# A change to a kernel

A Trainium2 kernel in raw Bass. Each change is traced through the code before it is run; then its result is given, and at the end why.

## The inputs

From the reference program:

~~~python
kernel_name = 'mk_xattn_ffn_d1_seqx_r8_b68cb5'
~~~

The reference program's inputs, by name, type and shape:

~~~text
x: float32 [8, 256, 128]
ctx_1024: float32 [8, 256, 128]
L0_xattn_W_Q: float32 [128, 128]
L0_xattn_W_K: float32 [128, 128]
L0_xattn_W_V: float32 [128, 128]
L0_xattn_W_O: float32 [128, 128]
L0_ffn_Wr: float32 [128, 8]
L0_ffn_br: float32 [8]
L0_ffn_W1: float32 [8, 128, 256]
L0_ffn_b1: float32 [8, 256]
L0_ffn_W2: float32 [8, 256, 128]
L0_ffn_b2: float32 [8, 128]
~~~

## The kernel

This version passes the check below. Parts that the changes do not touch are left out, as marked.

~~~python
from contextlib import ExitStack
import concourse.bass as bass
from concourse import mybir
F32 = mybir.dt.float32
F32R = mybir.dt.float32r
BF16 = mybir.dt.bfloat16
U32 = mybir.dt.uint32
I32 = mybir.dt.int32
ALU = mybir.AluOpType
ACT = mybir.ActivationFunctionType
AX = mybir.AxisListType
# ... lines 12 to 19 stand in the diff
    H, DH = 8, D // 8
    E = br.shape[0]
    HID = 2 * D
    TT = S // P
    NT = B * TT
    HC = HID // P
    PAIRS = H // 2
    UNITS = TT * TT
    HQ = H * P
    BANK = 512
    SCALE = float(DH) ** -0.5
    ROW = D + 1
# ... lines 32 to 39 left out
    BUFS, Y_BUFS, H_BUFS = 6, 6, 3
    with ExitStack() as stack:
        def sb(name, shape, dt=F32):
            return stack.enter_context(nc.sbuf_tensor(name, shape, dt))
        def ps(name, shape, dt=F32):
            return stack.enter_context(nc.psum_tensor(name, shape, dt))
        def sem(name):
            return stack.enter_context(nc.semaphore(name))
        ident = sb("ident", [P, P])
        neg_ident = sb("neg_ident", [P, P], F32R)
        before = sb("before", [P, P], BF16)
# ... lines 51 to 57 left out
        neg_half = sb("neg_half", [P, 2 * B])
# ... lines 59 to 71 left out
        xn = sb("xn", [P, 3, TT, D])
        xnT = sb("xnT", [P, S])
        q_parts = sb("q_parts", [P, 2, S], F32R)
# ... lines 75 to 81 stand in the diff
        e_sb = sb("e_sb", [P, UNITS, HQ])
        half_sum = sb("half_sum", [P, HQ // 2])
        quarter_sum = sb("quarter_sum", [P, HQ // 4])
        e_sum = sb("e_sum", [P, UNITS, P])
        log_sum = sb("log_sum", [P, UNITS, P])
        e_rcp = sb("e_rcp", [P, UNITS, P])
        attn = sb("attn", [P, 2, TT, H, S])
        headsT = sb("headsT", [P, S])
# ... lines 90 to 97 stand in the diff
        xrow = sb("xrow", [P, NT, 2, ROW])
        x1T = sb("x1T", [P, S])
# ... lines 100 to 109 left out
        pos = sb("pos", [P, 2, NT], U32)
        xg = [nc.dram_tensor(f"xg{g}", (E * region[g], ROW), F32, kind="Internal").ap() for g in range(len(GROUPS))]
        ytok = nc.dram_tensor("ytok", (2 * B * S, D), F32, kind="Internal").ap()
# ... lines 113 to 146 left out
        score_ps = ps("score_ps", [P, 2, HQ])
        kv_ps = ps("kv_ps", [P, BANK])
        post_ps = ps("post_ps", [P, BANK])
        h_ps = ps("h_ps", [P, BANK])
        xy_ps = ps("xy_ps", [P, BANK])
# ... lines 152 to 155 left out
        const_step, neg_half_made, ids_placed = (
# ... lines 157 to 161 left out
        q_done, q_hi_made, q_lo_made = sem("q_done"), sem("q_hi_made"), sem("q_lo_made")
        k_done, k_hi_made, k_lo_made = sem("k_done"), sem("k_hi_made"), sem("k_lo_made")
        q_spilled, k_spilled, k_spilled2 = sem("q_spilled"), sem("k_spilled"), sem("k_spilled2")
        k_stack_in, q_stack_in = [sem("k_stack_in0"), sem("k_stack_in1")], [sem("q_stack_in0"), sem("q_stack_in1")]
        v_done, v_taken = sem("v_done"), sem("v_taken")
        scores_done, max_made, shifted, exp_made = (
            sem("scores_done"), sem("max_made"), sem("shifted"), sem("exp_made"))
        sum_step = sem("sum_step")
        sum_made = [sem(f"sum_made{u}") for u in range(UNITS)]
# ... lines 171 to 178 stand in the diff
        x1T_done, x1T_taken, logits_done, logits_made = (
            sem("x1T_done"), sem("x1T_taken"), sem("logits_done"), sem("logits_made"))
        router_step, chosen_made, rank_done, slot_made, slot_step, pos_made = (
            sem("router_step"), sem("chosen_made"), sem("rank_done"), sem("slot_made"), sem("slot_step"), sem("pos_made"))
        gap_made, count_made, table_step, where_made, skip_made = (
            sem("gap_made"), sem("count_made"), sem("table_step"), sem("where_made"), sem("skip_made"))
        filled = [sem(f"filled{g}") for g in range(len(GROUPS))]
        sent = [sem(f"sent{g}") for g in range(len(GROUPS))]
        xt_in, wb_in = [sem(f"xt_in{k}") for k in range(BUFS)], [sem(f"wb_in{k}") for k in range(BUFS)]
        xg_done, xgT_taken, h_done, relu_made, y_done, ids_made, y_made = (
# ... lines 189 to 193 left out
        def wait(eng, semaphore, n):
            if n > 0:
                eng.wait_ge(semaphore, n)
# ... lines 197 to 201 left out
        def last_of_group(n):
            g, at = group_at(n)
            return first_tile[g] + tiles[g] - 1
        def beats_in(i):
            start = sum(FFN_BEATS.get(j, 0) for j in range(i))
            return range(start, start + FFN_BEATS.get(i, 0))
        FREE = sum(FFN_BEATS.values())
# ... lines 209 to 220 stand in the diff
            return h_ps[:, 0:HC * P]
# ... lines 222 to 232 stand in the diff
            return sum(1 for k in range(n) if sum_by(k // UNITS, k % UNITS) == "pool")
        block = stack.enter_context(nc.Block())
        @block.sync
        def _(sp):
            def spill_k(b):
                sp.wait_ge(k_hi_made, b + 1)
                sp.wait_ge(k_lo_made, b + 1)
                for part, spilled in enumerate((k_spilled, k_spilled2)):
                    src = k_parts[:, part, :].bitcast(F32).unsqueeze(1).to_broadcast([P, 2, S])
# ... lines 242 to 246 left out
            def load_k_stack(b):
# ... lines 248 to 250 left out
                for copy in range(2):
                    src = k_scratch[b % 2, copy].rearrange("(j r) c s -> (r c) j s", r=2 * DH)
                    sp.dma_start(k_stack[64 * copy:64 * copy + 64, b % 2, :, :].bitcast(F32),
                                 src).then_inc(k_stack_in[b % 2], 16)
            def load_q_stack(b):
# ... lines 256 to 258 left out
                src = q_scratch[b % 2].rearrange("(j o d) c s -> o (d c) j s", o=2, d=DH)
# ... lines 260 to 287 left out
            def load_y(b):
                g = group_of[b]
                if b == GROUPS[g][0]:
                    upto_tile = first_tile[g] + tiles[g]
                    for k in range(Y_BUFS):
                        sp.wait_ge(y_sent[k], 16 * len(range(k, upto_tile, Y_BUFS)))
                wait(sp, out_made, b - 3)
                src = ytok.rearrange("(c t p) d -> c p t d", c=2, p=P)
                for c in range(2):
                    sp.dma_start(y_in[:, b % 4, c], src[c, :, TT * b:TT * b + TT, :]).then_inc(y_in_here[b % 4], 16)
# ... lines 298 to 305 stand in the diff
                    if u == 2:
                        load_k_stack(b + 2)
# ... lines 308 to 324 left out
            load_k_stack(1)
            load_q_stack(1)
# ... lines 327 to 333 stand in the diff
            for b in GROUPS[0]:
                load_y(b)
            for n in range(tiles[0] + 8, sum(tiles)):
                load_tile(n)
            for b in GROUPS[0]:
# ... lines 339 to 343 left out
            for k in range(4):
                sp.wait_ge(stored[k], 16 * len(range(k, B, 4)))
        @block.tensor
        def _(pe):
            def project_k(b):
                pe.wait_ge(ctx_in[b] if b < 2 else ctx_rest_in, 16)
# ... lines 350 to 356 stand in the diff
                nc.tensor.matmul(kv_ps[:, 0:S], neg_ident[:], k_parts[:, 0, :], start=False, stop=True,
                                 skip_group_check=True).then_inc(k_low_done, 1)
            def low_q(b):
                pe.wait_ge(q_hi_made, b + 1)
                nc.tensor.matmul(kv_ps[:, 0:S], neg_ident[:], q_parts[:, 0, :], start=False, stop=True,
                                 skip_group_check=True).then_inc(q_low_done, 1)
            def transpose_xn(b):
# ... lines 364 to 366 left out
                for t in range(TT):
                    mm = nc.tensor.transpose(kv_ps[:, t * P:(t + 1) * P], xn[:, b % 3, t, :], ident[:])
                mm.then_inc(xnT_done, 1)
            def project_q(b):
# ... lines 371 to 381 stand in the diff
                mm.then_inc(v_done, 1)
            def scores(b, u):
                n, kt, qt = UNITS * b + u, u // TT, u % TT
# ... lines 385 to 387 left out
                wait(pe, exp_made, n - 1)
                for j in range(PAIRS):
                    mm = nc.tensor.matmul(
# ... lines 391 to 394 left out
            def subtract_max(b, u):
                pe.wait_ge(max_made, UNITS * b + u + 1)
                m4 = shift_m[:, u % 2, :].unsqueeze(1).to_broadcast([P, BANK // P, P])
                for half in range(2):
                    mm = nc.tensor.matmul(score_ps[:, u % 2, half * BANK:(half + 1) * BANK], neg_ident[:], m4,
                                          start=False, stop=True, skip_group_check=True)
                mm.then_inc(shifted, 1)
            def head_sum(b, u):
# ... lines 403 to 416 stand in the diff
                pe.wait_ge(attn_made, UNITS * (b + 1))
                pe.wait_ge(v_taken, b + 1)
                wait(pe, slot_made, b)
                if b and group_end(b - 1):
                    pe.wait_ge(count_made, group_of[b - 1] + 1)
                for odd in range(2):
# ... lines 423 to 429 stand in the diff
            def project_out(b):
                pe.wait_ge(heads_taken, b + 1)
                for t in range(TT):
                    mm = nc.tensor.matmul(post_ps[:, t * P:(t + 1) * P], headsT[:, t * P:(t + 1) * P],
                                          w_qkvo[:, 3, :], start=True, stop=True)
                mm.then_inc(wo_done, 1)
            def transpose_x1(b):
                pe.wait_ge(x1_made, b + 1)
                pe.wait_ge(x1n_made, b + 1)
                for t in range(TT):
                    mm = nc.tensor.transpose(post_ps[:, t * P:(t + 1) * P], xrow[:, TT * b + t, 0, 0:D], ident[:])
                mm.then_inc(x1T_done, 1)
            def route(b):
                pe.wait_ge(x1T_taken, b + 1)
                for t in range(TT):
                    mm = nc.tensor.matmul(post_ps[:, t * E:(t + 1) * E], x1T[:, t * P:(t + 1) * P], wr_sb[:],
                                          start=True, stop=True)
                mm.then_inc(logits_done, 1)
            def rank(b):
                g = group_of[b]
                pe.wait_ge(chosen_made, b + 1)
                at, head = TT * b, TT * GROUPS[g][0]
                nc.tensor.matmul(post_ps[:, 32:32 + TT * E], before[:], chosen[:, at:at + TT, :].rearrange("p t e -> p (t e)"),
                                 start=True, stop=False, skip_group_check=True)
                for t in range(head, at):
                    nc.tensor.matmul(post_ps[:, 32:32 + TT * E], ones[:], chosen[:, t:t + 1, :].to_broadcast([P, TT, E]),
                                     start=False, stop=False, skip_group_check=True)
                nc.tensor.matmul(post_ps[:, 32 + E:32 + 2 * E], ones[:], chosen[:, at, :], start=False, stop=True,
                                 skip_group_check=True).then_inc(rank_done, 1)
                if group_end(b):
                    pe.wait_ge(slot_made, b + 1)
                    for t in range(head, at + TT):
                        mm = nc.tensor.matmul(post_ps[:, 64:64 + E], ones[:], chosen[:, t, :], start=(t == head),
                                              stop=(t == at + TT - 1), skip_group_check=True)
                    mm.then_inc(rank_done, 1)
            def transpose_tile(n):
                pe.wait_ge(xt_in[n % BUFS], 16 * (n // BUFS + 1))
                if roomy(n):
                    pe.wait_ge(exp_made, UNITS * B)
# ... lines 469 to 481 stand in the diff
                                          xgT[:, n % 3, :], start=True, stop=True)
                mm.then_inc(h_done, 1)
# ... lines 484 to 491 stand in the diff
                mm.then_inc(y_done, 1)
            def beat(n):
                last = last_of_group(n)
                if group_at(n)[1] == 0:
                    transpose_tile(n)
                    transpose_tile(n + 1)
                    expert_up(n)
                if n + 2 <= last:
                    transpose_tile(n + 2)
                if n + 1 <= last:
                    expert_up(n + 1)
                expert_down(n)
# ... lines 504 to 548 stand in the diff
            transpose_xn(0)
            project_q(0)
            project_k(1)
            transpose_xn(1)
            project_q(1)
# ... lines 554 to 563 stand in the diff
        @block.scalar
        def _(act):
            def take(dst, src, done, b, made):
                act.wait_ge(done, b + 1)
                nc.scalar.activation(dst, src, ACT.Copy).then_inc(made, 1)
            def normalise(dst, src, off, rstd, t):
                return nc.scalar.activation(dst, src, ACT.Identity, bias=off[:, t:t + 1], scale=rstd[:, t:t + 1])
            def make_xn(b):
                act.wait_ge(ln1_off_made, 1)
                wait(act, xnT_done, b - 2)
                for t in range(TT * b, TT * b + TT):
# ... lines 575 to 591 stand in the diff
                op.then_inc(x1n_made, 1)
            def take_k_lo(b):
                act.wait_ge(k_low_done, b - 1)
                nc.scalar.activation(k_parts[:, 1, :], kv_ps[:, 0:S], ACT.Copy).then_inc(k_lo_made, 1)
            def take_q_lo(b):
                act.wait_ge(q_low_done, b - 1)
                nc.scalar.activation(q_parts[:, 1, :], kv_ps[:, 0:S], ACT.Copy).then_inc(q_lo_made, 1)
            def take_k_hi(b):
                wait(act, k_spilled, 16 * b)
                wait(act, k_spilled2, 16 * b)
                take(k_parts[:, 0, :], kv_ps[:, 0:S], k_done, b, k_hi_made)
            def take_xnT(b):
                wait(act, q_done, b)
                take(xnT[:], kv_ps[:, 0:S], xnT_done, b, xnT_taken)
            def take_q_hi(b):
# ... lines 607 to 616 stand in the diff
                act.wait_ge(shifted, n + 1)
                wait(act, attn_made, n - 3)
                nc.scalar.activation(e_sb[:, u, :], score_ps[:, u % 2, :], ACT.Exp, scale=SCALE).then_inc(exp_made, 1)
# ... lines 620 to 639 stand in the diff
            def relu(n):
                act.wait_ge(h_done, n + 1)
                wait(act, y_done, n - H_BUFS + 1)
                for c in range(HC):
                    op = nc.scalar.activation(hT[:, n % H_BUFS, c, :], hidden(n)[:, c * P:(c + 1) * P], ACT.Relu,
                                              bias=wb[:, n % BUFS, B1_AT + c:B1_AT + c + 1])
                op.then_inc(relu_made, 1)
            def beat(n):
                last = last_of_group(n)
                if group_at(n)[1] == 0:
                    take_xgT(n)
                    take_xgT(n + 1)
                    relu(n)
                if n + 2 <= last:
                    take_xgT(n + 2)
                if n + 1 <= last:
                    relu(n + 1)
            def gates_exp(g):
                act.wait_ge(gap_made, GROUPS[g][-1] + 1)
                at = slice(TT * GROUPS[g][0], TT * GROUPS[g][-1] + TT)
                nc.scalar.activation(gap_exp[:, at], gap[:, at], ACT.Exp).then_inc(gap_exp_made, 1)
# ... lines 661 to 698 stand in the diff
            x_rows = x.rearrange("b (t p) d -> p (b t) d", p=P)
# ... lines 700 to 703 left out
            act.dma_start(br_sb[:], br.unsqueeze(0).to_broadcast([P, E])).then_inc(small_in, 16)
            take_k_hi(0)
            take_xnT(0)
            take_q_hi(0)
            take_k_hi(1)
            take_xnT(1)
# ... lines 710 to 716 stand in the diff
            for n in range(tiles[0], sum(tiles)):
                beat(n)
        @block.vector
        def _(dve):
# ... lines 721 to 736 left out
            def add_residual(b):
                dve.wait_ge(wo_done, b + 1)
                nc.vector.tensor_tensor(x1[:, TT * b:TT * b + TT, :].rearrange("p t d -> p (t d)"), post_ps[:, 0:S],
                                        x_all[:, TT * b:TT * b + TT, :].rearrange("p t d -> p (t d)"),
                                        ALU.add).then_inc(x1_made, 1)
            def ln2(b):
                dve.wait_ge(x1_made, b + 1)
                for t in range(TT):
                    op = nc.vector.bn_stats(ln2_stats[:, t, :], x1[:, TT * b + t, :])
                op.then_inc(ln2_step, 1)
                dve.wait_ge(ln2_step, 2 * b + 1)
                for t in range(TT):
# ... lines 749 to 754 stand in the diff
                nc.vector.tensor_tensor(q_parts[:, 1, :], kv_ps[:, 0:S], q_parts[:, 0, :].bitcast(F32),
                                        ALU.subtract).then_inc(q_lo_made, 1)
            def k_lo(b):
                wait(dve, k_spilled2, 16 * b)
# ... lines 759 to 765 left out
            def head_sum(b, u):
                if sum_by(b, u) != "dve":
                    return
                dve.wait_ge(exp_made, UNITS * b + u + 1)
                nc.vector.tensor_reduce(e_sum[:, u, :], e_sb[:, u, :].rearrange("p (h q) -> p q h", h=H),
                                        AX.X, ALU.add).then_inc(sum_made[u], 1)
            def normalize(b, u):
                kt, qt = u // TT, u % TT
                dve.wait_ge(rcp_made, UNITS * b + u + 1)
                if u == 0:
# ... lines 776 to 782 stand in the diff
                dve.wait_ge(logits_done, b + 1)
                nc.vector.tensor_tensor(logits[:], post_ps[:, 0:TT * E].rearrange("p (t e) -> p t e", e=E),
                                        br_sb[:].unsqueeze(1).to_broadcast([P, TT, E]), ALU.add).then_inc(logits_made, 1)
# ... lines 786 to 798 left out
                for c in range(2):
                    nc.vector.tensor_tensor(onehot[:, c], iota8[:].unsqueeze(1).to_broadcast([P, TT, E]),
                                            top2_at[:, c, :].unsqueeze(2).to_broadcast([P, TT, E]),
                                            ALU.is_equal).then_inc(router_step, 1)
# ... lines 803 to 813 stand in the diff
                dve.wait_ge(slot_step, 3 * b + 2)
                nc.vector.tensor_reduce(pos_f[:], slot_of[:], AX.X, ALU.add).then_inc(slot_step, 1)
                dve.wait_ge(slot_step, 3 * b + 3)
                nc.vector.tensor_copy(pos[:, :, TT * b:TT * b + TT], pos_f[:]).then_inc(pos_made, 1)
# ... lines 818 to 864 left out
            def give_y(n):
                g, at = group_at(n)
                if at == 0:
                    dve.wait_ge(skip_made, g + 1)
                wait(dve, y_sent[n % Y_BUFS], 16 * (n // Y_BUFS))
                dve.wait_ge(xt_in[n % BUFS], 16 * (n // BUFS + 1))
                nc.vector.tensor_tensor(ids[:, n % Y_BUFS:n % Y_BUFS + 1], xt[:, n % BUFS, D:D + 1].bitcast(U32), skip[g][:, at:at + 1],
                                        ALU.max).then_inc(ids_made, 1)
                dve.wait_ge(y_done, n + 1)
                nc.vector.tensor_tensor(y[:, n % Y_BUFS, :], y_ps(n), wb[:, n % BUFS, B2_AT:B2_AT + D], ALU.add).then_inc(y_made, 1)
# ... lines 875 to 882 left out
            def combine(b):
# ... lines 884 to 894 left out
                for t in range(TT):
                    at = TT * b + t
                    op = nc.vector.scalar_tensor_tensor(out=y_out[:, b % 4, t, :], in0=y_in[:, b % 4, 1, t, :],
                                                        scalar=gate2[:, at:at + 1], in1=with_y1[:, b % 2, t, :],
                                                        op0=ALU.mult, op1=ALU.add)
                op.then_inc(out_made, 1)
            def turn(n):
                b, u = divmod(n, UNITS)
# ... lines 903 to 922 stand in the diff
            dve.wait_ge(x0_in, 16)
# ... lines 924 to 926 left out
            nc.vector.memset(v_pad[:], 0.0).then_inc(v_zeroed, 1)
# ... lines 928 to 936 left out
            ln1(2 * TT, NT, 2)
# ... lines 938 to 944 stand in the diff
            make_gates(0)
            make_gates(1)
            for k, n in enumerate(range(tiles[0] + 8, sum(tiles))):
                if k % 2 == 0 and k // 2 < len(GROUPS[0]):
                    combine(GROUPS[0][k // 2])
# ... lines 950 to 953 left out
        def _(pool):
# ... lines 955 to 958 left out
            def head_sum(b, u):
                if sum_by(b, u) != "pool":
                    return
                at = 2 * pool_sums(UNITS * b + u)
                pool.wait_ge(exp_made, UNITS * b + u + 1)
                e = e_sb[:, u, :]
                nc.gpsimd.tensor_tensor(half_sum[:], e[:, 0:HQ // 2], e[:, HQ // 2:HQ], ALU.add).then_inc(sum_step, 1)
                pool.wait_ge(sum_step, at + 1)
                nc.gpsimd.tensor_tensor(quarter_sum[:], half_sum[:, 0:HQ // 4], half_sum[:, HQ // 4:HQ // 2],
                                        ALU.add).then_inc(sum_step, 1)
# ... lines 969 to 986 stand in the diff
                nc.gpsimd.indirect_dma_start(
                    ytok, bass.IndirectOffsetOnAxis(ap=ids[:, n % Y_BUFS:n % Y_BUFS + 1], axis=0), y[:, n % Y_BUFS, :], None,
# ... lines 989 to 1008 stand in the diff
            nc.gpsimd.memset(ones[:], 1.0).then_inc(const_step, 1)
            nc.gpsimd.memset(tri[:], 1.0).then_inc(const_step, 1)
            nc.gpsimd.memset(fill[:, 0:D], 0.0).then_inc(const_step, 1)
# ... lines 1012 to 1030 left out
            for e in range(E):
                nc.gpsimd.memset(iota8[:, e:e + 1], float(e))
                nc.gpsimd.memset(at_k[:, e:e + 1], float(e * P))
                for g in range(len(GROUPS)):
                    nc.gpsimd.memset(e_row[g][:, e:e + 1], float(e * region[g]))
            nc.gpsimd.iota(iota_tile[:], pattern=[[1, MAXT]], base=0, channel_multiplier=0,
                           allow_small_or_imprecise_dtypes=True)
# ... lines 1038 to 1044 stand in the diff
def kernel(x, ctx_1024, L0_xattn_W_Q, L0_xattn_W_K, L0_xattn_W_V, L0_xattn_W_O, L0_ffn_Wr, L0_ffn_br,
           L0_ffn_W1, L0_ffn_b1, L0_ffn_W2, L0_ffn_b2):
# ... lines 1047 to 1049 left out
    E, HID = L0_ffn_b1.shape
# ... lines 1051 to 1075 left out
~~~

## The check

Each version is built for the chip and then run in the instruction-level simulator with its race detector on. The run must end, and the outputs must be finite and agree with the reference within bounds. A version can fail by a data race, a semaphore race, a deadlock, NaN or inf, wrong values, a read of memory that it has not written, or a refusal by the build. The simulator fills memory that was never written with NaN and refuses most reads of bytes that still belong to an earlier tile.

## Change 1, to the kernel above

~~~diff
--- before.py
+++ after.py
@@ -12,8 +12,9 @@
 P = 128
 EPS = 1e-5
 GROUPS = ((0, 1, 2, 3), (4, 5, 6, 7))
-FFN_BEATS = {24: 1, 25: 1, 26: 1, 27: 1, 28: 1, 29: 1, 30: 1, 31: 1, 32: 2, 33: 2, 34: 2, 35: 2, 36: 3, 37: 2, 38: 2}
-HEAD_SUMS = (("pool", "pool", "pool", "pe"),) * 6 + (("pool", "pe", "pool", "pe"),) * 2
+FFN_BEATS = {25: 1, 26: 1, 27: 2, 28: 2, 29: 2, 30: 2, 31: 2, 32: 2, 33: 2, 34: 1, 35: 1, 36: 1, 37: 1, 38: 2, 39: 1}
+EARLY = 6
+HEAD_SUMS = (("pool", "pe", "pool", "pe"),) * EARLY + (("pool", "dve", "pool", "dve"),) * 2
 NOWHERE = 1 << 16
 def build(nc, x, ctx_t, w_attn, wr, br, w_experts, out):
     B, S, D = x.shape
@@ -75,7 +76,7 @@
         k_parts = sb("k_parts", [P, 2, S], F32R)
         k_stack = sb("k_stack", [P, 2, PAIRS, S], F32R)
         q_stack = sb("q_stack", [P, 2, PAIRS, 2, S], F32R)
-        v_pad = sb("v_pad", [P, 2, TT, H, 32])
+        v_pad = sb("v_pad", [P, 3, TT, H, 32])
         q_scratch = nc.dram_tensor("q_scratch", (2, P, 2, S), F32, kind="Internal").ap()
         k_scratch = nc.dram_tensor("k_scratch", (2, 2, P, 2, S), F32, kind="Internal").ap()
         shift_m = sb("shift_m", [P, 2, P], F32R)
@@ -90,8 +91,7 @@
         x1 = sb("x1", [P, NT, D])
         ln2_stats = sb("ln2_stats", [P, TT, 6])
         ln2_mv = sb("ln2_mv", [P, TT, 2])
-        ln2_log = sb("ln2_log", [P, TT])
-        eps = sb("eps", [P, 1])
+        ln2_var = sb("ln2_var", [P, TT])
         ln2_rstd = sb("ln2_rstd", [P, TT])
         ln2_neg = sb("ln2_neg", [P, TT])
         ln2_off = sb("ln2_off", [P, TT])
@@ -171,8 +171,8 @@
         log_made, rcp_made, attn_made = sem("log_made"), sem("rcp_made"), sem("attn_made")
         av_done, heads_taken, wo_done, x1_made = (
             sem("av_done"), sem("heads_taken"), sem("wo_done"), sem("x1_made"))
-        ln2_step, ln2_neg_made, ln2_log_made, ln2_rstd_made, x1n_made, xrow_made = (
-            sem("ln2_step"), sem("ln2_neg_made"), sem("ln2_log_made"), sem("ln2_rstd_made"), sem("x1n_made"), sem("xrow_made"))
+        ln2_step, ln2_var_made, ln2_neg_made, ln2_rstd_made, x1n_made, xrow_made = (
+            sem("ln2_step"), sem("ln2_var_made"), sem("ln2_neg_made"), sem("ln2_rstd_made"), sem("x1n_made"), sem("xrow_made"))
         ln1_off_step, ln1_off_made, ln2_off_made = (
             sem("ln1_off_step"), sem("ln1_off_made"), sem("ln2_off_made"))
         k_low_done, q_low_done = sem("k_low_done"), sem("q_low_done")
@@ -209,12 +209,14 @@
         assert FREE == tiles[0]
         def roomy(n):
             return n >= FREE
+        def mid_beat(i):
+            return beats_in(i)[0:1]
+        def late_beats(i):
+            return beats_in(i)[1:]
         def sum_by(b, u):
             return HEAD_SUMS[b][u]
-        def sum_ps(b, u):
-            if b < 6:
-                return xy_ps[:, 0:P]
-            return kv_ps[:, u // 2 * P:u // 2 * P + P]
+        def rcp_at(b, u):
+            return h_ps[:, 0:P] if b < EARLY else e_rcp[:, u, :]
         def hidden(n):
             if roomy(n) and n % 2:
                 return score_ps[:, 0, 0:HC * P]
@@ -222,11 +224,11 @@
         def xgT_ps(n):
             if roomy(n):
                 return score_ps[:, 1, n % 2 * BANK:n % 2 * BANK + P]
+            return kv_ps[:, 0:P]
+        def y_ps(n):
+            if roomy(n) and n % 2:
+                return score_ps[:, 0, BANK:BANK + P]
             return xy_ps[:, 0:P]
-        def y_ps(n):
-            if roomy(n):
-                return score_ps[:, 0, BANK:BANK + P] if n % 2 else xy_ps[:, 0:P]
-            return xy_ps[:, 256:256 + P]
         SLOTS = UNITS * B
         PERIODS = B + 2
         def pool_sums(n):
@@ -298,8 +300,13 @@
             def store(b):
                 sp.wait_ge(out_made, b + 1)
                 sp.dma_start(out[b].rearrange("(t p) d -> p t d", p=P), y_out[:, b % 4]).then_inc(stored[b % 4], 16)
+            def copy_rows(b):
+                sp.wait_ge(x1n_made, b + 1)
+                sp.dma_start(xrow[:, TT * b:TT * b + TT, 1, 0:D], xrow[:, TT * b:TT * b + TT, 0, 0:D]).then_inc(xrow_made, 16)
             def turn(n):
                 b, u = divmod(n, UNITS)
+                if u == 1 and 0 <= b - 2 < B:
+                    copy_rows(b - 2)
                 if b + 2 < B:
                     if u == 1:
                         spill_k(b + 2)
@@ -327,7 +334,7 @@
             sp.dma_start(ctxT[:, 2:B, :], ctx_t[2:B].rearrange("b d s -> d b s")).then_inc(ctx_rest_in, 16)
             for g in range(len(GROUPS)):
                 prefill(g)
-            for n in range(UNITS * PERIODS):
+            for n in range(UNITS * PERIODS + 1):
                 turn(n)
             for n in range(tiles[0], tiles[0] + 8):
                 load_tile(n)
@@ -350,7 +357,8 @@
                 if b == 1:
                     pe.wait_ge(q_hi_made, 1)
                     pe.wait_ge(q_lo_made, 1)
-                wait(pe, v_taken, b - 1)
+                if b > 1:
+                    pe.wait_ge(v_taken, b)
                 nc.tensor.matmul(kv_ps[:, 0:S], w_qkvo[:, 1, :], ctxT[:, b, :], start=True, stop=True).then_inc(k_done, 1)
             def low_k(b):
                 pe.wait_ge(k_hi_made, b + 1)
@@ -371,11 +379,9 @@
                 pe.wait_ge(xnT_taken, b + 1)
                 nc.tensor.matmul(kv_ps[:, 0:S], w_qkvo[:, 0, :], xnT[:], start=True, stop=True).then_inc(q_done, 1)
             def project_v(b):
-                pe.wait_ge(q_hi_made, min(b + 2, B))
-                pe.wait_ge(q_lo_made, min(b + 2, B))
+                pe.wait_ge(q_hi_made, max(b + 1, 2))
+                pe.wait_ge(q_lo_made, max(b + 1, 2))
                 wait(pe, v_taken, b)
-                if b == B - 1:
-                    pe.wait_ge(log_made, UNITS * b - 2)
                 for t in range(TT):
                     mm = nc.tensor.matmul(kv_ps[:, t * P:(t + 1) * P], ctxT[:, b, t * P:(t + 1) * P],
                                           w_qkvo[:, 2, :], start=True, stop=True)
@@ -403,14 +409,9 @@
                 if not 0 <= b < B or sum_by(b, u) != "pe":
                     return
                 pe.wait_ge(exp_made, UNITS * b + u + 1)
-                if b < 6:
-                    wait(pe, log_made, UNITS * (b - 1) + u + 1)
-                else:
-                    pe.wait_ge(v_taken, B if u == UNITS - 1 or b > 6 else B - 1)
-                    pe.wait_ge(q_lo_made, B)
-                    wait(pe, log_made, UNITS * b + u - 2)
+                wait(pe, log_made, UNITS * b + u - 1)
                 for h in range(H):
-                    mm = nc.tensor.matmul(sum_ps(b, u), ident[:], e_sb[:, u, h * P:(h + 1) * P],
+                    mm = nc.tensor.matmul(xy_ps[:, 0:P], ident[:], e_sb[:, u, h * P:(h + 1) * P],
                                           start=(h == 0), stop=(h == H - 1))
                 mm.then_inc(sum_made[u], 1)
             def attend_values(b):
@@ -423,7 +424,7 @@
                     for kt in range(TT):
                         for g in range(PAIRS):
                             h = 2 * g + odd
-                            mm = nc.tensor.matmul(post_ps[32 * g:32 * g + 32, 0:S], v_pad[:, b % 2, kt, h, :],
+                            mm = nc.tensor.matmul(post_ps[32 * g:32 * g + 32, 0:S], v_pad[:, b % 3, kt, h, :],
                                                   attn[:, b % 2, kt, h, :], start=(odd == 0 and kt == 0),
                                                   stop=(odd == 1 and kt == TT - 1))
                 mm.then_inc(av_done, 1)
@@ -469,13 +470,13 @@
                     pe.wait_ge(log_made, UNITS * B)
                     wait(pe, xgT_taken, n - 1)
                 else:
-                    wait(pe, log_made, UNITS * 6)
+                    pe.wait_ge(v_taken, B)
                     wait(pe, xgT_taken, n)
-                    wait(pe, y_made, n - 2)
                 nc.tensor.transpose(xgT_ps(n), xt[:, n % BUFS, 0:D], ident[:]).then_inc(xg_done, 1)
             def expert_up(n):
                 pe.wait_ge(wb_in[n % BUFS], 16 * (n // BUFS + 1))
                 pe.wait_ge(xgT_taken, n + 1)
+                pe.wait_ge(attn_made, UNITS * EARLY)
                 wait(pe, relu_made, n - 1 if roomy(n) and roomy(n - 1) else n)
                 for c in range(HC):
                     mm = nc.tensor.matmul(hidden(n)[:, c * P:(c + 1) * P], wb[:, n % BUFS, c * P:(c + 1) * P],
@@ -484,8 +485,7 @@
             def expert_down(n):
                 pe.wait_ge(relu_made, n + 1)
                 wait(pe, y_made, n - 1 if roomy(n) and roomy(n - 1) else n)
-                if not roomy(n):
-                    pe.wait_ge(xgT_taken, min(n + 2, last_of_group(n)) + 1)
+                pe.wait_ge(log_made, UNITS * EARLY)
                 for c in range(HC):
                     mm = nc.tensor.matmul(y_ps(n), hT[:, n % H_BUFS, c, :], wb[:, n % BUFS, W2_AT + c * D:W2_AT + (c + 1) * D],
                                           start=(c == 0), stop=(c == HC - 1))
@@ -504,45 +504,45 @@
             def turn(n):
                 b, u = divmod(n, UNITS)
                 old, done, coming = b - 2, b - 1, b + 2
-                if u == 2 and 0 <= old < B:
-                    rank(old)
+                if u == 1:
+                    if coming < B:
+                        low_k(coming)
+                    if 0 <= old < B:
+                        transpose_x1(old)
+                elif u == 2:
+                    if coming < B:
+                        project_q(coming)
+                    if 0 <= old < B:
+                        rank(old)
+                elif u == 3:
+                    if coming < B:
+                        project_v(coming)
                 if n < SLOTS:
                     subtract_max(b, u)
                 if u == 0:
-                    if 0 <= old < B:
-                        transpose_x1(old)
                     if coming < B:
                         project_k(coming)
-                    head_sum(b - 1, UNITS - 1)
+                elif u == 1:
                     if 0 <= old < B:
                         route(old)
-                elif u == 1:
-                    if coming < B:
-                        low_k(coming)
-                    if b < B:
-                        head_sum(b, 0)
                     if coming < B:
                         transpose_xn(coming)
                 elif u == 2:
-                    if coming < B:
-                        project_q(coming)
-                    if b < B:
-                        head_sum(b, 1)
                     if 0 <= done < B:
                         attend_values(done)
+                    if coming < B:
+                        low_q(coming)
                 else:
-                    if coming < B:
-                        low_q(coming)
-                    if b < B:
-                        head_sum(b, 2)
                     if 0 <= done < B:
                         project_out(done)
-                    if 0 <= b + 1 < B:
-                        project_v(b + 1)
-                for m in beats_in(n):
+                for m in mid_beat(n):
                     beat(m)
                 if n + 2 < SLOTS:
                     scores((n + 2) // UNITS, (n + 2) % UNITS)
+                if n < SLOTS:
+                    head_sum(b, u)
+                for m in late_beats(n):
+                    beat(m)
             pe.wait_ge(ident_made, 1)
             pe.wait_ge(wq_in, 16)
             project_k(0)
@@ -554,10 +554,11 @@
             scores(0, 0)
             scores(0, 1)
             project_v(0)
+            project_v(1)
             pe.wait_ge(neg_ident_made, 1)
             pe.wait_ge(small_in, 32)
             pe.wait_ge(pool_made, 1)
-            for n in range(UNITS * PERIODS):
+            for n in range(UNITS * PERIODS + 1):
                 turn(n)
             for n in range(tiles[0], sum(tiles)):
                 beat(n)
@@ -575,17 +576,6 @@
                     op = normalise(xn[:, b % 3, t - TT * b, :], x_all[:, t, :], ln1_off, ln1_rstd, t)
                 op.then_inc(xn_made, 1)
             def make_x1n(b):
-                act.wait_ge(ln2_neg_made, b + 1)
-                if b == 0:
-                    act.wait_ge(neg_half_made, 3)
-                nc.scalar.activation(ln2_log[:], ln2_mv[:, :, 1], ACT.Ln, bias=eps[:, 0:1]).then_inc(ln2_log_made, 1)
-                act.wait_ge(ln2_log_made, b + 1)
-                nc.scalar.activation(ln2_rstd[:], ln2_log[:], ACT.Exp, scale=-0.5).then_inc(ln2_rstd_made, 1)
-                act.wait_ge(ln2_rstd_made, b + 1)
-                for t in range(TT):
-                    op = nc.scalar.activation(ln2_off[:, t:t + 1], ln2_neg[:, t:t + 1], ACT.Copy,
-                                              scale=ln2_rstd[:, t:t + 1])
-                op.then_inc(ln2_off_made, 1)
                 act.wait_ge(ln2_off_made, b + 1)
                 for t in range(TT):
                     op = normalise(xrow[:, TT * b + t, 0, 0:D], x1[:, TT * b + t, :], ln2_off, ln2_rstd, t)
@@ -607,10 +597,10 @@
                 wait(act, q_spilled, 16 * b)
                 take(q_parts[:, 0, :], kv_ps[:, 0:S], q_done, b, q_hi_made)
             def take_v(b):
-                wait(act, av_done, b - 1)
+                wait(act, av_done, b - 2)
                 if b == 0:
                     act.wait_ge(v_zeroed, 1)
-                dst = v_pad[:, b % 2].rearrange("p k (j o) (a d) -> p (k j) (o a) d", o=2, d=DH)[:, :, 0:4:3, :]
+                dst = v_pad[:, b % 3].rearrange("p k (j o) (a d) -> p (k j) (o a) d", o=2, d=DH)[:, :, 0:4:3, :]
                 take(dst, kv_ps[:, 0:S].rearrange("p (n o d) -> p n o d", o=2, d=DH), v_done, b, v_taken)
             def exponentiate(b, u):
                 n = UNITS * b + u
@@ -620,20 +610,17 @@
             def invert_sum(b, u):
                 n = UNITS * b + u
                 act.wait_ge(sum_made[u], b + 1)
-                src = sum_ps(b, u) if sum_by(b, u) == "pe" else e_sum[:, u, :]
+                src = xy_ps[:, 0:P] if sum_by(b, u) == "pe" else e_sum[:, u, :]
                 nc.scalar.activation(log_sum[:, u, :], src, ACT.Ln).then_inc(log_made, 1)
                 act.wait_ge(log_made, n + 1)
-                nc.scalar.activation(e_rcp[:, u, :], log_sum[:, u, :], ACT.Exp, scale=-1.0).then_inc(rcp_made, 1)
+                wait(act, attn_made, min(n, UNITS * EARLY - 1) if b < EARLY else n - 3)
+                nc.scalar.activation(rcp_at(b, u), log_sum[:, u, :], ACT.Exp, scale=-1.0).then_inc(rcp_made, 1)
             def take_heads(b):
                 wait(act, wo_done, b)
                 take(headsT[:], post_ps[:, 0:S], av_done, b, heads_taken)
             def take_x1T(b):
                 wait(act, logits_done, b)
                 take(x1T[:], post_ps[:, 0:S], x1T_done, b, x1T_taken)
-            def copy_rows(b):
-                act.wait_ge(x1n_made, b + 1)
-                nc.scalar.activation(xrow[:, TT * b:TT * b + TT, 1, 0:D], xrow[:, TT * b:TT * b + TT, 0, 0:D],
-                                     ACT.Copy).then_inc(xrow_made, 1)
             def take_xgT(n):
                 wait(act, h_done, n - 2)
                 take(xgT[:, n % 3, :], xgT_ps(n), xg_done, n, xgT_taken)
@@ -661,38 +648,40 @@
             def turn(n):
                 b, u = divmod(n, UNITS)
                 old, done, coming = b - 2, b - 1, b + 2
-                if u == 3 and 0 <= done < B:
-                    take_heads(done)
+                if u == 1:
+                    if coming < B:
+                        take_k_lo(coming)
+                    if 0 <= old < B:
+                        take_x1T(old)
+                elif u == 2:
+                    if coming < B:
+                        take_q_hi(coming)
+                elif u == 3:
+                    if 0 <= done < B:
+                        take_heads(done)
                 if n < SLOTS:
                     exponentiate(b, u)
-                if u == 0:
-                    if 0 <= old < B:
-                        take_x1T(old)
-                    if coming < B:
-                        take_k_hi(coming)
-                elif u == 1:
-                    if coming < B:
-                        take_k_lo(coming)
-                    if 0 <= old < B:
-                        copy_rows(old)
                 if 0 < n <= SLOTS:
                     invert_sum((n - 1) // UNITS, (n - 1) % UNITS)
-                if u == 1:
+                for m in mid_beat(n):
+                    beat(m)
+                if u == 0:
+                    if coming < B:
+                        take_k_hi(coming)
+                    if 0 <= old < B:
+                        make_x1n(old)
+                    if b + 3 < B:
+                        make_xn(b + 3)
+                elif u == 1:
                     if coming < B:
                         take_xnT(coming)
                 elif u == 2:
                     if coming < B:
-                        take_q_hi(coming)
-                    if b + 3 < B:
-                        make_xn(b + 3)
-                elif u == 3:
-                    if coming < B:
                         take_q_lo(coming)
-                    if 0 <= b + 1 < B:
-                        take_v(b + 1)
-                    if 0 <= done < B:
-                        make_x1n(done)
-                for m in beats_in(n):
+                else:
+                    if coming < B:
+                        take_v(coming)
+                for m in late_beats(n):
                     beat(m)
             act.dma_start(w_qkvo[:], w_attn).then_inc(wq_in, 16)
             nc.scalar.preload_act_table_set("natural_log_exp_and_others")
@@ -710,7 +699,8 @@
             take_q_hi(1)
             make_xn(2)
             take_v(0)
-            for n in range(UNITS * PERIODS):
+            take_v(1)
+            for n in range(UNITS * PERIODS + 1):
                 turn(n)
             gates_exp(0)
             gates_exp(1)
@@ -749,6 +739,8 @@
                     op = nc.vector.bn_aggr(ln2_mv[:, t, :], ln2_stats[:, t, :])
                 op.then_inc(ln2_step, 1)
                 dve.wait_ge(ln2_step, 2 * b + 2)
+                wait(dve, ln2_off_made, b)
+                nc.vector.tensor_scalar(ln2_var[:], ln2_mv[:, :, 1], EPS, None, ALU.add).then_inc(ln2_var_made, 1)
                 nc.vector.tensor_scalar(ln2_neg[:], ln2_mv[:, :, 0], -1.0, None, ALU.mult).then_inc(ln2_neg_made, 1)
             def q_lo(b):
                 dve.wait_ge(q_hi_made, b + 1)
@@ -776,7 +768,7 @@
                     wait(dve, av_done, b - 1)
                 nc.vector.tensor_tensor(attn[:, b % 2, kt, :, qt * P:(qt + 1) * P],
                                         e_sb[:, u, :].rearrange("p (h q) -> p h q", h=H),
-                                        e_rcp[:, u, :].unsqueeze(1).to_broadcast([P, H, P]),
+                                        rcp_at(b, u).unsqueeze(1).to_broadcast([P, H, P]),
                                         ALU.mult).then_inc(attn_made, 1)
             def choose_experts(b):
                 at = 5 * b
@@ -803,11 +795,12 @@
                 dve.wait_ge(router_step, at + 5)
                 nc.vector.tensor_tensor(chosen[:, TT * b:TT * b + TT, :], onehot[:, 0], onehot[:, 1],
                                         ALU.add).then_inc(chosen_made, 1)
-            def place_rows(b):
+            def take_rank(b):
                 g = group_of[b]
                 dve.wait_ge(rank_done, b + 1 + sum(1 for c in range(b) if group_end(c)))
                 nc.vector.tensor_tensor(slot[:], post_ps[:, 32:32 + TT * E].rearrange("p (t e) -> p t e", e=E),
                                         e_row[g][:].unsqueeze(1).to_broadcast([P, TT, E]), ALU.add).then_inc(slot_made, 1)
+            def place_rows(b):
                 dve.wait_ge(slot_made, b + 1)
                 for c in range(2):
                     nc.vector.tensor_tensor(slot_of[:, c], onehot[:, c], slot[:], ALU.mult).then_inc(slot_step, 1)
@@ -903,20 +896,24 @@
                 old, done = b - 2, b - 1
                 if 0 < n < SLOTS:
                     head_max(b, u)
+                if u == 2 and 0 <= old < B:
+                    take_rank(old)
                 if 0 < n <= SLOTS:
                     head_sum((n - 1) // UNITS, (n - 1) % UNITS)
+                for m in late_beats(n - 1):
+                    give_y(m)
+                if 2 <= n < SLOTS + 2:
+                    normalize((n - 2) // UNITS, (n - 2) % UNITS)
                 if u == 1 and 0 <= old < B:
                     choose_experts(old)
-                if u == 3 and 0 <= done < B:
-                    add_residual(done)
-                    ln2(done)
-                if 2 <= n < SLOTS + 2:
-                    normalize((n - 2) // UNITS, (n - 2) % UNITS)
                 if u == 2 and 0 <= old < B:
                     place_rows(old)
                     if group_end(old):
                         make_table(group_of[old])
-                for m in beats_in(n):
+                if u == 3 and 0 <= done < B:
+                    add_residual(done)
+                    ln2(done)
+                for m in mid_beat(n):
                     give_y(m)
             TABLE_STEPS = 20
             nc.vector.memset(q_stack[:, 0].bitcast(F32), 0.0).then_inc(q_zeroed[0], 1)
@@ -938,7 +935,7 @@
             dve.wait_ge(small_in, 32)
             dve.wait_ge(pool_made, 1)
             head_max(0, 0)
-            for n in range(UNITS * PERIODS):
+            for n in range(UNITS * PERIODS + 1):
                 turn(n)
             for n in range(tiles[0], tiles[0] + 8):
                 give_y(n)
@@ -969,18 +966,26 @@
                 pool.wait_ge(sum_step, at + 2)
                 nc.gpsimd.tensor_tensor(e_sum[:, u, :], quarter_sum[:, 0:P], quarter_sum[:, P:2 * P],
                                         ALU.add).then_inc(sum_made[u], 1)
-            def send_rows(b):
+            def ln2_end(b):
+                pool.wait_ge(ln2_var_made, b + 1)
+                wait(pool, x1n_made, b)
+                nc.gpsimd.tensor_tensor(ln2_rstd[:], ln2_var[:], neg_half[:, 0:TT], ALU.pow).then_inc(ln2_rstd_made, 1)
+                pool.wait_ge(ln2_rstd_made, b + 1)
+                pool.wait_ge(ln2_neg_made, b + 1)
+                nc.gpsimd.tensor_tensor(ln2_off[:], ln2_neg[:], ln2_rstd[:], ALU.mult).then_inc(ln2_off_made, 1)
+            def send_rows(b, t):
                 g = group_of[b]
-                if b == GROUPS[g][0]:
-                    pool.wait_ge(filled[g], 16)
-                pool.wait_ge(pos_made, b + 1)
-                pool.wait_ge(x1n_made, b + 1)
-                pool.wait_ge(xrow_made, b + 1)
+                if t == 0:
+                    if b == GROUPS[g][0]:
+                        pool.wait_ge(filled[g], 16)
+                    pool.wait_ge(pos_made, b + 1)
+                    pool.wait_ge(x1n_made, b + 1)
+                    pool.wait_ge(xrow_made, 16 * (b + 1))
+                at = TT * b + t
                 for c in range(2):
-                    for t in range(TT * b, TT * b + TT):
-                        nc.gpsimd.indirect_dma_start(
-                            xg[g], bass.IndirectOffsetOnAxis(ap=pos[:, c, t:t + 1], axis=0), xrow[:, t, c, :], None,
-                        ).then_inc(sent[g], 16)
+                    nc.gpsimd.indirect_dma_start(
+                        xg[g], bass.IndirectOffsetOnAxis(ap=pos[:, c, at:at + 1], axis=0), xrow[:, at, c, :], None,
+                    ).then_inc(sent[g], 16)
             def send_y(n):
                 pool.wait_ge(ids_made, n + 1)
                 pool.wait_ge(y_made, n + 1)
@@ -989,20 +994,25 @@
                     bounds_check=2 * B * S - 1, oob_is_err=False).then_inc(y_sent[n % Y_BUFS], 16)
             def turn(n):
                 b, u = divmod(n, UNITS)
+                if u == 0 and 0 <= b - 2 < B:
+                    ln2_end(b - 2)
+                if u == 3 and 0 <= b - 2 < B:
+                    send_rows(b - 2, 0)
+                if u == 0 and 0 <= b - 3 < B:
+                    send_rows(b - 3, 1)
                 if n < SLOTS:
                     head_sum(b, u)
-                if u == 2 and 0 <= b - 2 < B:
-                    send_rows(b - 2)
-                for m in beats_in(n):
+                for m in late_beats(n - 1):
+                    send_y(m)
+                for m in mid_beat(n):
                     send_y(m)
             nc.gpsimd.memset(neg_half[:], -0.5).then_inc(neg_half_made, 1)
             nc.gpsimd.memset(minus_one[:], -1.0).then_inc(neg_half_made, 1)
-            nc.gpsimd.memset(eps[:], EPS).then_inc(neg_half_made, 1)
             nc.gpsimd.memset(ident[:], 0.0).then_inc(ident_zeroed, 1)
             pool.wait_ge(ident_zeroed, 1)
             nc.gpsimd.affine_select(out=ident[:], in_=ident[:], compare_op=ALU.not_equal, fill=1.0, base=0,
                                     pattern=[[-1, P]], channel_multiplier=1).then_inc(ident_made, 1)
-            pool.wait_ge(neg_half_made, 3)
+            pool.wait_ge(neg_half_made, 2)
             ln1_rstd_of(0, TT, 0)
             ln1_rstd_of(TT, 2 * TT, 1)
             nc.gpsimd.memset(q_stack[:, 1].bitcast(F32), 0.0).then_inc(q_zeroed[1], 1)
@@ -1038,7 +1048,7 @@
             nc.gpsimd.iota(row_no[:], pattern=[[0, 1]], base=0, channel_multiplier=1,
                            allow_small_or_imprecise_dtypes=True).then_inc(pool_made, 1)
             pool.wait_ge(ids_placed, 1)
-            for n in range(UNITS * PERIODS):
+            for n in range(UNITS * PERIODS + 1):
                 turn(n)
             for n in range(tiles[0], sum(tiles)):
                 send_y(n)
~~~

### Trace

1. The hunks, in order.
- FFN_BEATS is rescheduled to turns 25–39. EARLY=6 is new, and HEAD_SUMS becomes pool/pe for batches 0–5 and pool/dve for 6–7.
- v_pad grows to three slots. ln2_log and eps go; ln2_var and ln2_var_made arrive.
- `rcp_at` puts early reciprocals in h_ps. Sums use xy_ps, early xgT kv_ps, y xy_ps.
- `copy_rows` moves from ScalarE to an SP DMA, 16 per batch on xrow_made. Every loop gains turn 40.
- PE: waits change in project_k, project_v, head_sum, transpose_tile, expert_up and expert_down; turn is reordered.
- ScalarE: LN2 is cut down, take_v uses slot b%3, turn is reordered.
- VectorE: ln2_var is added, take_rank is split out, turn is reordered.
- Pool: `ln2_end` is new, send_rows is split by t, and neg_half_made now reaches 2.

2. Beat count. Turns 25 and 26 give 2, 27–33 give 14, 34–37 give 4, 38 gives 2, 39 gives 1: 23. The old table gives 8+8+3+2+2 = 23, so `assert FREE == tiles[0]` still holds. mid_beat and late_beats slice a range, and the order mid(n), late(n), mid(n+1) is the same on all engines, with VectorE and Pool doing late(n) in turn n+1. Turn 40 covers late(39), which is empty, and send_rows(7,1).

3. h_ps holds one reciprocal at a time. Does unit n overwrite n-1 before it is read? ScalarE waits attn_made ≥ n for b<6, so normalize(n-1) is complete. For n=0 the wait vanishes; for n=23 it is 23. From n=24 e_rcp has four slots and `n - 3` covers unit n-4. Progress: ScalarE turn n inverts n-1 and needs normalize(n-2), in VectorE turn n, which needs the reciprocal from ScalarE turn n-1. No cycle. The multiply reads one PSUM tensor (h_ps) and one SBUF tensor, within the page's one-PSUM-input limit for VectorE.

4. Does expert_up collide with those reads in h_ps? It has `pe.wait_ge(attn_made, UNITS * EARLY)`, 24. normalize(23) is in VectorE turn 25, before that turn's give_y, and its reciprocal comes in ScalarE turn 24. PE's first beat in turn 25 can proceed.

5. xy_ps. PE sums fall on odd units only. For unit n the wait is log_made ≥ n-1, which means unit n-2 has been read. ScalarE reaches log n-1 in its turn n-1, and PE sums at the tail of turn n, so this moves. expert_down waits log_made ≥ 24, past the last PE sum. Later y tiles are held by y_made ≥ n; at the roomy edge tile 23 goes to score_ps and tile 24 waits y_made 23, which covers tile 22 in xy_ps.

6. kv_ps order per period: K, K low, xnT, Q, Q low, V.
- project_k(2) waits v_taken 2, and both startup V takes supply it. project_v(0) and (1) wait q_hi and q_lo at 2; project_v(2) waits 3.
- Batch 7's V is at turn 23. transpose_tile waits v_taken 8 and then xgT_taken ≥ n. The lost waits on y_made and xgT_taken belonged to sharing xy_ps; xgT and y now have different banks.
- transpose_xn's waits stand in lines left out; its place between K low and Q is kept.

7. v_pad with b%3: take_v(b) waits av_done ≥ b-2, so batch b-3 has been used. At b=3 that is attend_values(0), PE turn 6; take_v(3) is in ScalarE turn 7. The memset covers `v_pad[:]`, all slots. Growth is 2 KiB per partition, and no total can be formed.

8. post_ps and the turn order. For period b:
- ScalarE u0 makes x1n(b-2), PE u1 transposes it, ScalarE u1 takes x1T before its exp, PE routes after subtract_max, and VectorE chooses.
- PE u2 ranks, VectorE u2 take_rank comes before normalize, and attend_values waits `slot_made`.
- At group end rank waits slot_made before its second part; attend_values then waits count_made. In turn 22 VectorE needs normalize(20) before make_table; ScalarE made that reciprocal in turn 21. make_table's body is left out.
- u3: take_heads precedes exp, project_out waits heads_taken, and add_residual waits wo_done.

9. LN2 on Pool. VectorE waits ln2_off_made ≥ b before writing ln2_var and ln2_neg, so Pool has read the old ones. Pool waits ln2_var_made, then x1n_made ≥ b before overwriting ln2_rstd, then ln2_rstd_made and ln2_neg_made. ScalarE's ln2_off_made wait also covers ln2_rstd, since Pool waited for it. The pow reads neg_half, whose memset Pool waits for with `neg_half_made, 2`; the printed wait on 3 is gone with eps.

10. xrow_made counted by DMAs: can batch b+1's increments satisfy the wait for b? The Trainium skill's DMA page warns that two DMAs in flight sharing a semaphore can fill each other's count. Copy b+1 needs x1n_made b+2, hence ln2_end(b+1), which Pool issues only after its own wait in send_rows(b,0). So the copies are never in flight together at that wait. Closed. Splitting t=1 into the next period only delays rows whose waits are already met.

11. Mixed increments on sum_made[1] and [3]: PE supplies 1–6, VectorE 7–8. VectorE's first waits exp_made 26, which ScalarE reaches after consuming the earlier counts, so the order is fixed. For Pool, exp(n+2) follows ScalarE's wait for sum n, which protects quarter_sum from reuse.

12. Could SP stall? copy_rows(b-2) at u1 waits on ScalarE u0 and precedes the spills, which need ScalarE u1. If SP holds for sent[0], that completes at Pool turn 24; batch 7's stack is not needed until PE turn 26. How far ahead SP loads tiles is in lines left out, so the interplay of copy_rows with tile loads cannot be traced fully. Printed lines give no cycle.

13. make_xn moves to u0. For b=3 in turn 0 it waits xnT_done 1, done at startup; the statistics wait is the same single ln1_off_made as for batch 2.

14. Weighing. No fault follows from the printed lines. The riskiest accesses are the single-slot reciprocal in h_ps, closed by `min(n, UNITS * EARLY - 1)` and expert_up's attn_made wait, and the shared xrow_made, closed by Pool's own order. The residual risk is a hang around SP's unseen tile loads. The forecast is a pass.

Verdict before the run: it passes the check (chance of passing: 77 in 100).

### Result

The version passed the check.

## Why change 1 passed

A near version deadlocked:

~~~text
DeadlockException: Deadlock detected!
simulate(): machine quiescent with 8 timeline(s) still parked — deadlock:
  Core 0: SP is stuck at I-980 (EventSemaphore, just before kernel.py:286): sent1 (Sem184) is 224 and must be >= 256. Everything found on this core that adds to it has run; PL I-5321 (DMACopy, kernel.py:986) is the last in program order.
  Core 0: PL is stuck at I-5333 (EventSemaphore, just before kernel.py:992): ids_made (Sem202) is 23 and must be >= 24. DVE I-4694 (TensorTensor, kernel.py:864) would add 1, but DVE is stuck at it; 22 more instructions would add to it.
[cut]
~~~

From that version to this one:

~~~diff
--- before.py
+++ after.py
@@ -335,5 +335,5 @@
             for g in range(len(GROUPS)):
                 prefill(g)
-            for n in range(UNITS * PERIODS):
+            for n in range(UNITS * PERIODS + 1):
                 turn(n)
             for n in range(tiles[0], tiles[0] + 8):
@@ -559,5 +559,5 @@
             pe.wait_ge(small_in, 32)
             pe.wait_ge(pool_made, 1)
-            for n in range(UNITS * PERIODS):
+            for n in range(UNITS * PERIODS + 1):
                 turn(n)
             for n in range(tiles[0], sum(tiles)):
@@ -701,5 +701,5 @@
             take_v(0)
             take_v(1)
-            for n in range(UNITS * PERIODS):
+            for n in range(UNITS * PERIODS + 1):
                 turn(n)
             gates_exp(0)
@@ -936,5 +936,5 @@
             dve.wait_ge(pool_made, 1)
             head_max(0, 0)
-            for n in range(UNITS * PERIODS):
+            for n in range(UNITS * PERIODS + 1):
                 turn(n)
             for n in range(tiles[0], tiles[0] + 8):
@@ -1049,5 +1049,5 @@
                            allow_small_or_imprecise_dtypes=True).then_inc(pool_made, 1)
             pool.wait_ge(ids_placed, 1)
-            for n in range(UNITS * PERIODS):
+            for n in range(UNITS * PERIODS + 1):
                 turn(n)
             for n in range(tiles[0], sum(tiles)):
~~~

The fragile place is the last scatter of routed rows. `send_rows` now runs half at a time, and Pool calls its second half with `if u == 0 and 0 <= b - 3 < B`. With `PERIODS = B + 2` and B = 8, batch 7's second half needs b = 10, u = 0, which is turn 40. Only `range(UNITS * PERIODS + 1)` on Pool reaches it; the old range stops at 39.

The near version's message fits by count. Each half issues two indirect DMAs that add 16 each to `sent[g]`. A group of four batches has 16 DMAs, so 256; dropping one half leaves 224, exactly "sent1 (Sem184) is 224 and must be >= 256". All increments found had run. SP therefore stuck. Pool, stuck at ids_made 23, had finished its 23 scheduled tiles and was waiting for the first tile after the loop; VectorE was stuck at the instruction that would add to it, likely for a tile load SP had not issued.

By the printed code, turn 40 does work only on Pool: `late_beats(39)` is empty, since turn 39 has one beat, and the printed PE, ScalarE and VectorE guards are all false. The old kernel sent both halves at u = 2 of b - 2, turn 38 for batch 7, so 40 turns sufficed. The deciding rule, a wait above the sum of all increments issued, comes from the code and message.

The trace in hindsight. The forecast was right. Step 2 decided it: "Turn 40 covers late(39), which is empty, and send_rows(7,1)". It stopped short of totalling `sent[1]` (16 DMAs, 256; 224 without turn 40), and step 14 named other places as riskiest, the h_ps slot and xrow_made.

The beat total (23), the turns 6, 7, 22, 23, 24 and 26, and the semaphore values were recounted and agree.

Step 12 left the SP tile loads open because they rest on left-out lines; so do parts of steps 6 and 8. The pass settles the doubt about an SP hang under the simulator, not on a chip. The near version's hang was indeed at SP, but through a missing Pool increment, not through `copy_rows`.

To carry over. When a change splits a software-pipelined step and moves part of it to a later turn, compute the turn of the last batch's last part against the loop bound, and total the semaphore increments against the final wait.
